# A change to a kernel

A Trainium2 kernel in raw Bass. Each change is traced through the code before it is run; then its result is given, and at the end why.

## The kernel

This version passes the check below. Parts that the changes do not touch are left out, as marked.

~~~python
from contextlib import ExitStack
import concourse.bass as bass
from concourse import mybir
ALU = mybir.AluOpType
ACT = mybir.ActivationFunctionType
AX_X = mybir.AxisListType.X
F32 = mybir.dt.float32
F32R = mybir.dt.float32r
F16 = mybir.dt.float16
BF16 = mybir.dt.bfloat16
U32 = mybir.dt.uint32
P = 128
TB = 4
RAW_SLOTS = 6
EARLY_SLOTS = 1
AHEAD = 4
WT_SLOTS = 12
TP_BANKS = 3
TURN_SLOTS = 4
TURN_LEAD, HIGH_LEAD, LOW_LEAD = 5, 4, 4
LOW_SHARE = 3
REFILL = 12
GATE_FROM, UP_FROM, DOWN_UNTIL = 1, 33, 3
GATE_EVERY, UP_EVERY, DOWN_EVERY = 3, 4, 2
ATT_SLOTS = 4
PROBS_BY, VALUES_BY = 3, 1
LEAD = 3
EPS = 1e-5
MASKED = -1e30
def plan_blocks(n_ctx, n_kv, n_q):
    blocks = [("ctx", i) for i in range(n_ctx)]
    others = [(kind, i) for i in range(n_kv) for kind in "kv"]
    assert len(others) == AHEAD
    for g in range(AHEAD):
        blocks += [others[g], ("q", g)]
    for g in range(AHEAD, n_q):
        blocks += [("dense", g - AHEAD), ("q", g)]
    return blocks + [("dense", g) for g in range(n_q - AHEAD, n_q)]
def perceiver_layer_kernel(nc: bass.Bass, x, ctx_in, w_qkv, w_dense, w_gate, w_up, w_down, out):
    _, S, D = x.shape
    SK = ctx_in.shape[1]
    HD = w_dense.shape[1]
    M = w_gate.shape[0]
    DH = 128
    KVD = (w_qkv.shape[0] - HD) // 2
    KVH = KVD // DH
    G = HD // KVD
    BW = TB * P
    assert S == P and D == BW and G == TB and SK % BW == 0 and M % (4 * 64) == 0
    SCALE = float(DH) ** -0.5
    NCTX, NKV, NQ = SK // BW, KVD // BW, HD // BW
    BLOCKS = plan_blocks(NCTX, NKV, NQ)
    NB = len(BLOCKS)
    EARLY_BLOCKS = RAW_SLOTS + EARLY_SLOTS
    NU = NB * TB
# ... lines 56 to 62 left out
    PC_IN = D // 4 // 64
    PC_DN = M // 4 // 64
    JG, JD = M // 32, D // 32
    NF = -(-PC_DN // 2)
    with ExitStack() as ctx:
        def sb(name, shape, dt=F32):
            return ctx.enter_context(nc.sbuf_tensor(name, shape, dt))
        def sem(name):
            return ctx.enter_context(nc.semaphore(name))
        raw = sb("raw", [P, RAW_SLOTS, TB, BW])
# ... lines 73 to 76 left out
        x_sb = sb("x_sb", [P, D])
        x1_sb = sb("x1_sb", [P, D])
        xn_sb = sb("xn_sb", [P, D])
        xT_hi = sb("xT_hi", [P, TB, P], F32R)
        xT_lo = sb("xT_lo", [P, TB, P], F32R)
        kT = sb("kT", [P, KVH, P])
        v_hi = sb("v_hi", [P, KVH, P], F32R)
        v_lo = sb("v_lo", [P, KVH, P], F32R)
        qk_sb = sb("qk_sb", [P, BW])
        qT = sb("qT", [P, G * P])
        p_sb = sb("p_sb", [P, G, P])
        pT_hi = sb("pT_hi", [P, G * P], F32R)
        pT_lo = sb("pT_lo", [P, G * P], F32R)
        aT_hi = sb("aT_hi", [P, ATT_SLOTS, G, P], F32R)
        aT_lo = sb("aT_lo", [P, ATT_SLOTS, G, P], F32R)
        ident = sb("ident", [P, P])
        ident_b = sb("ident_b", [P, P], BF16)
        mask = sb("mask", [P, G, P], BF16)
        stats = sb("stats", [P, 3, 2, 6])
        mv = sb("mv", [P, 3, 2])
        rstd = sb("rstd", [P, 3])
        var_eps = sb("var_eps", [P, 3])
        minus_half = sb("minus_half", [P, 1])
        x_max = sb("x_max", [P, NCTX])
        x_negmax = sb("x_negmax", [P, 2])
        x_sum = sb("x_sum", [P, NCTX])
        x_tot = sb("x_tot", [P, 2])
        s_max = sb("s_max", [P, NQ, G])
        s_negmax = sb("s_negmax", [P, NQ, G])
        s_sum = sb("s_sum", [P, NQ, G])
        s_inv = sb("s_inv", [P, NQ, G])
        flat = ffn_wt[:].rearrange("p a b -> p (a b)")
        xp_sb = flat[:, 0:SK].rearrange("p (b n) -> p b n", b=NCTX)
        xpT_sb = flat[:, SK:2 * SK].rearrange("p (b n) -> p b n", b=NCTX)
        early = flat[:, 2 * SK:2 * SK + EARLY_SLOTS * TB * BW].rearrange("p (s t n) -> p s t n", s=EARLY_SLOTS, t=TB)
        def raw_slot(b):
            if b < EARLY_BLOCKS:
                return b, (raw[:, b] if b < RAW_SLOTS else early[:, b - RAW_SLOTS]), None
            if b == NB - 1:
                return raw_slot(NB - 5)[0], raw[:, raw_slot(NB - 5)[0]], NB - 5
            s = (b - EARLY_BLOCKS) % RAW_SLOTS
            return s, raw[:, s], (b - EARLY_BLOCKS if b < EARLY_BLOCKS + RAW_SLOTS else b - RAW_SLOTS)
        def raw_count(b):
            before = raw_slot(b)[2]
            parts = 4 if by_dve[TB * b] else 0 if b == 0 else 1
            return 16 * parts + (0 if before is None else raw_count(before))
        GROW = M * 2
        area = raw[:].rearrange("p s t n -> p (s t n)")
        down_blocks = (NB - 7, NB - 6)
        down_at = raw_slot(down_blocks[0])[0] * TB * BW
        down_raw = area[:, down_at:down_at + GROW]
        x2_sb, out_sb = area[:, 0:D], area[:, D:2 * D]
        x3T_hi, x3T_lo = (area[:, n * D:n * D + D // 2].bitcast(F16).rearrange("p (c t) -> p c t", c=TB)
                          for n in (2, 3))
        silu_sb = [area[:, (4 + f) * D:(5 + f) * D] for f in range(NF)]
        h_sb = [area[:, (8 + f) * D:(9 + f) * D] for f in range(NF)]
        assert 12 * D <= down_at and raw_slot(down_blocks[1])[0] == raw_slot(down_blocks[0])[0] + 1
        assert 2 * PC_DN + 2 * NF <= 2 * WT_SLOTS and 2 * NF <= WT_SLOTS
        down_w = [wt_hi[:, k] if k < WT_SLOTS else wt_lo[:, 2 * NF + k - WT_SLOTS] for k in range(2 * PC_DN)]
        hT_hi, hT_lo = wt_lo[:, 0:NF], wt_lo[:, NF:2 * NF]
        bank = [ctx.enter_context(nc.psum_tensor(f"bank{i}", [P, BW], F32)) for i in range(8)]
        tp = bank[0:TP_BANKS]
        x_scores = bank[3:3 + NCTX]
        norm_bank = [[bank[7], bank[6]], [bank[5], bank[6]], [bank[5], bank[6]]]
        x_half = [bank[7][:, 0:D // 2], bank[3][:, 0:D // 2]]
        scores, xpose, att_out, dense = bank[4:8]
        dense_last = bank[3]
        def proj_bank(n):
            return dense if n % 2 == 0 and n < 2 * NKV + AHEAD else bank[3]
        raw_landed = [sem(f"raw_landed{i}") for i in range(EARLY_BLOCKS)]
        ctx0_landed = [sem(f"ctx0_landed{c}") for c in range(TB)]
        x_landed = sem("x_landed")
        ffn_landed = [sem(f"ffn_landed{i}") for i in range(3)]
        out_stored = sem("out_stored")
        consts_ready = sem("consts_ready")
        unit_transposed = sem("unit_transposed")
        unit_turned = sem("unit_turned")
        hi_ready = sem("hi_ready")
        turned_hi_ready = sem("turned_hi_ready")
        shared_lo_ready = sem("shared_lo_ready")
        lo_ready = sem("lo_ready")
        turned_lo_ready = sem("turned_lo_ready")
        unit_used = sem("unit_used")
        dense_half = sem("dense_half")
        var_ready = sem("var_ready")
        rstd_ready = sem("rstd_ready")
        norm_ready = sem("norm_ready")
        normT_ready = sem("normT_ready")
        xpose_ready = sem("xpose_ready")
        normT_hi_ready = sem("normT_hi_ready")
        normT_lo_ready = sem("normT_lo_ready")
        qkT_ready = sem("qkT_ready")
        x_negmax_ready = sem("x_negmax_ready")
        x_exp_ready = sem("x_exp_ready")
        x_pT_ready = sem("x_pT_ready")
        x_pT_copied = sem("x_pT_copied")
        x_pv_done = sem("x_pv_done")
        qk_copied = sem("qk_copied")
        v_hi_ready = sem("v_hi_ready")
        v_lo_ready = sem("v_lo_ready")
        scored = sem("scored")
        negmax_ready = sem("negmax_ready")
        exp_ready = sem("exp_ready")
        inv_ready = sem("inv_ready")
        probs_ready = sem("probs_ready")
        pT_ready = sem("pT_ready")
        pT_hi_ready = sem("pT_hi_ready")
        pT_lo_ready = sem("pT_lo_ready")
        att_ready = sem("att_ready")
        aT_hi_ready = sem("aT_hi_ready")
        aT_lo_ready = sem("aT_lo_ready")
        dve_done = sem("dve_done")
        ffn_wt_ready = [sem(f"ffn_wt_ready{i}") for i in range(3)]
        gate_ready = sem("gate_ready")
        up_ready = sem("up_ready")
        silu_ready = sem("silu_ready")
        h_ready = sem("h_ready")
        hT_ready = sem("hT_ready")
# ... lines 195 to 199 left out
        def block_src(kind, i):
            if kind == "dense":
                return w_dense[:, i * BW:(i + 1) * BW].rearrange("(t p) n -> p t n", p=P)
            return ctx_in[0][i * BW:(i + 1) * BW].rearrange("(t p) n -> p t n", p=P)
        def wait_lo(eng, u):
            signal = shared_lo_ready if shared[u] else turned_lo_ready if by_dve[u] else lo_ready
            eng.wait_ge(signal, nth_low[u] + 1)
        def quadrant_src(kind, i, q):
            rows = {"q": w_qkv[0:HD], "k": w_qkv[HD:HD + KVD], "v": w_qkv[HD + KVD:]}[kind]
            return rows[i * BW:(i + 1) * BW, q * P:(q + 1) * P].rearrange("(j b) d -> b j d", b=32)
        def wait_block_used(eng, b):
            if by_dve[TB * b]:
                eng.wait_ge(unit_turned, nth[TB * b + TB - 1] + 1)
            else:
                eng.wait_ge(unit_transposed, nth[TB * b + TB - 1] + 1)
# ... lines 215 to 221 left out
        PROJ = [k for k in BLOCKS if k[0] in "kvq"]
        QK = [k for k in PROJ if k[0] != "v"]
        COPY, XPOSE, SCORE, EXP, INVERSE, PROBS, VALUES = range(7)
# ... lines 225 to 240 left out
        X_AHEAD = NCTX * TB + TURN_SLOTS
        PV_AHEAD = NCTX * TB + WT_SLOTS
        STEPS = range(NCTX * TB, NU)
        AFTER_NORM = [0, NCTX]
        def ahead(step, lead):
            return max(step + lead + 1, PV_AHEAD + lead - HIGH_LEAD + (step - STEPS[0]) * REFILL // 16)
        def due(step, stage):
            return [k for k in PROJ if when.get((k, stage)) == step]
# ... lines 249 to 261 left out
            def load_ffn(w, i):
                pc = ffn_pc[w]
                dst = ffn_raw[w].bitcast(F16).rearrange("p (j d) -> p j d", j=ffn_j[w])
                src = ffn_dram[w][:, i * pc * 64:(i + 1) * pc * 64].rearrange("(j b) d -> b j d", b=32)
                sp.dma_start(dst[32 * i:32 * i + 32], src).then_inc(ffn_landed[w], 16)
# ... lines 267 to 300 left out
        CONSTS = 7
        @block.gpsimd
        def _(pool):
            def inverse_root(k):
                pool.wait_ge(var_ready, k + 1)
                nc.gpsimd.tensor_tensor(rstd[:, k:k + 1], var_eps[:, k:k + 1], minus_half[:],
                                        ALU.pow).then_inc(rstd_ready, 1)
# ... lines 308 to 318 left out
            def lows_to(n):
                for u in range(done[0], min(n, NU)):
                    if by_dve[u] and not shared[u]:
                        pool.wait_ge(turned_hi_ready, nth[u] + 1)
                        nc.gpsimd.tensor_tensor(wt_lo[:, u % WT_SLOTS, :], turned[:, nth[u] % TURN_SLOTS, :],
                                                wt_hi[:, u % WT_SLOTS, :].bitcast(F32),
                                                ALU.subtract).then_inc(turned_lo_ready, 1)
                done[0] = max(done[0], min(n, NU))
# ... lines 327 to 339 left out
        def _(pe):
            done = [0]
            def transposes_to(n):
                for u in range(done[0], min(n, NU)):
                    if by_dve[u]:
                        continue
                    b, c = divmod(u, TB)
                    slot, src, _ = raw_slot(b)
                    tp_bank = tp[nth[u] % TP_BANKS]
                    if b == 0:
                        pe.wait_ge(ctx0_landed[c], 16)
                    elif c == 0:
                        pe.wait_ge(raw_landed[slot], raw_count(b))
                    if nth[u] >= TP_BANKS:
                        wait_lo(pe, tp_units[nth[u] - TP_BANKS])
                    for t in range(TB):
                        last = nc.tensor.transpose(tp_bank[:, t * P:(t + 1) * P],
                                                   src[:, t, c * P:(c + 1) * P], ident[:])
                    last.then_inc(unit_transposed, 1)
                done[0] = max(done[0], min(n, NU))
            def transpose4(dst, tile_of, signal):
                for t in range(TB):
                    last = nc.tensor.transpose(dst[:, t * P:(t + 1) * P], tile_of(t), ident[:])
                last.then_inc(signal, 1)
            def transpose_norm(k):
                for n in range(2):
                    pe.wait_ge(norm_ready, 2 * k + n + 1)
                    for t in range(2):
                        last = nc.tensor.transpose(norm_bank[k][n][:, t * P:(t + 1) * P],
                                                   xn_sb[:, (2 * n + t) * P:(2 * n + t + 1) * P], ident[:])
                    last.then_inc(normT_ready, 1)
            def left(n):
                kind, i = PROJ[n]
                if kind == "v":
                    pe.wait_ge(v_lo_ready, i + 1)
                else:
                    pe.wait_ge(qk_copied, QK.index(PROJ[n]) + 1)
            def product(u):
                b, c = divmod(u, TB)
                kind, i = BLOCKS[b]
                first, final = c == 0, c == TB - 1
                if kind == "dense":
                    hi, lo, dst = aT_hi[:, i % ATT_SLOTS, c, :], aT_lo[:, i % ATT_SLOTS, c, :], dense
                    first, final = first and i == 0, final and i == NQ - 1
                    if c == 0:
                        pe.wait_ge(aT_lo_ready, i + 1)
                    if first:
                        left(2 * NKV + AHEAD - 2)
                elif kind == "ctx":
                    hi, lo, dst = xT_hi[:, c, :], xT_lo[:, c, :], x_scores[i]
                else:
                    n = PROJ.index((kind, i))
                    hi, lo, dst = xT_hi[:, c, :], xT_lo[:, c, :], proj_bank(n)
                    if c == 0 and n >= 2:
                        left(n - 1 if proj_bank(n) is proj_bank(n - 1) else n - 2)
                wait_lo(pe, u)
                w_hi, w_lo = wt_hi[:, u % WT_SLOTS, :], wt_lo[:, u % WT_SLOTS, :]
                if b in AFTER_NORM:
                    k = AFTER_NORM.index(b)
                    pe.wait_ge(normT_hi_ready, 2 * k + c // 2 + 1)
                    nc.tensor.matmul(dst[:], hi, w_hi, start=first, stop=False)
                    nc.tensor.matmul(dst[:], hi, w_lo, start=False, stop=False)
                    if c == TB - 1:
                        for t in range(TB):
                            pe.wait_ge(normT_lo_ready, 2 * k + t // 2 + 1)
                            w_hi = wt_hi[:, (u - c + t) % WT_SLOTS, :]
                            nc.tensor.matmul(dst[:], xT_lo[:, t, :], w_hi, start=False,
                                             stop=(t == TB - 1)).then_inc(unit_used, 1)
                elif b == NB - 1:
                    s = slice(0, BW // 2)
                    nc.tensor.matmul(dst[:, s], hi, w_hi[:, s], start=False, stop=False)
                    nc.tensor.matmul(dst[:, s], hi, w_lo[:, s], start=False, stop=False)
                    mm = nc.tensor.matmul(dst[:, s], lo, w_hi[:, s], start=False, stop=final)
                    if c == TB - 1:
                        mm.then_inc(dense_half, 1)
                        s = slice(BW // 2, BW)
                        for t in range(TB):
                            hi, lo = aT_hi[:, i % ATT_SLOTS, t, :], aT_lo[:, i % ATT_SLOTS, t, :]
                            w_hi, w_lo = wt_hi[:, (u - c + t) % WT_SLOTS, s], wt_lo[:, (u - c + t) % WT_SLOTS, s]
                            nc.tensor.matmul(dense_last[:, s], hi, w_hi, start=(t == 0), stop=False)
                            nc.tensor.matmul(dense_last[:, s], hi, w_lo, start=False, stop=False)
                            nc.tensor.matmul(dense_last[:, s], lo, w_hi, start=False,
                                             stop=(t == TB - 1)).then_inc(unit_used, 1)
                else:
                    nc.tensor.matmul(dst[:], hi, w_hi, start=first, stop=False)
                    nc.tensor.matmul(dst[:], hi, w_lo, start=False, stop=False)
                    nc.tensor.matmul(dst[:], lo, w_hi, start=False, stop=final).then_inc(unit_used, 1)
            pe.wait_ge(consts_ready, CONSTS)
            transposes_to(1)
            transpose_norm(0)
            for u in range(NCTX * TB):
                transposes_to(u + LEAD + 1)
                product(u)
            for b in range(NCTX):
                pe.wait_ge(x_exp_ready, b + 1)
                transpose4(x_scores[b], lambda t: xp_sb[:, b, t * P:(t + 1) * P], x_pT_ready)
            for b in range(NCTX):
                pe.wait_ge(x_pT_copied, b + 1)
                last = b == NCTX - 1
                for n, t in ([(n, t) for n in range(2) for t in range(TB)] if last else
                             [(n, t) for t in range(TB) for n in range(2)]):
                    mm = nc.tensor.matmul(x_half[n], xpT_sb[:, b, t * P:(t + 1) * P],
                                          raw[:, b, t, n * D // 2:(n + 1) * D // 2],
                                          start=(b == 0 and t == 0), stop=(last and t == TB - 1))
                    if t == TB - 1 and (last or n == 1):
                        mm.then_inc(x_pv_done, 1)
            transpose_norm(1)
            transposed = {"qk": 0, "probs": 0}
            def xpose_left():
                if transposed["qk"] > 0:
                    pe.wait_ge(qkT_ready, transposed["qk"])
                if transposed["probs"] > 0:
                    pe.wait_ge(pT_lo_ready, transposed["probs"])
            def transpose_qk(j):
                pe.wait_ge(qk_copied, j + 1)
                xpose_left()
                transposed["qk"] += 1
                transpose4(xpose, lambda t: qk_sb[:, t * P:(t + 1) * P], xpose_ready)
            def score(g):
                pe.wait_ge(qkT_ready, QK.index(("q", g)) + 1)
                if g >= 1:
                    pe.wait_ge(exp_ready, G * g)
                nc.tensor.matmul(scores[:], ident_b[:], mask[:].rearrange("p g t -> p (g t)"),
                                 start=True, stop=False)
                for h in range(G):
                    s = slice(h * P, (h + 1) * P)
                    mm = nc.tensor.matmul(scores[:, s], qT[:, s], kT[:, g, :], start=False, stop=(h == G - 1))
                mm.then_inc(scored, 1)
            def transpose_probs(g):
                pe.wait_ge(probs_ready, g + 1)
                xpose_left()
                transposed["probs"] += 1
                transpose4(xpose, lambda t: p_sb[:, t, :], pT_ready)
            def values(g):
                pe.wait_ge(pT_lo_ready, g + 1)
                if g % TB == 0:
                    pe.wait_ge(v_lo_ready, g // TB + 1)
                if g >= 1:
                    pe.wait_ge(aT_lo_ready, g)
                nc.tensor.matmul(att_out[:], v_hi[:, g, :], pT_hi[:], start=True, stop=False)
                nc.tensor.matmul(att_out[:], v_hi[:, g, :], pT_lo[:], start=False, stop=False)
                nc.tensor.matmul(att_out[:], v_lo[:, g, :], pT_hi[:], start=False, stop=True).then_inc(att_ready, 1)
            for step in STEPS:
                transposes_to(step + LEAD + 1)
# ... lines 484 to 498 left out
            def gate_up(f):
                n = 64 * groups[f]
                if f == 0:
                    for w in range(2):
                        pe.wait_ge(ffn_wt_ready[w], ffn_ops[w])
                if f == NF - 1:
                    pe.wait_ge(h_ready, 1)
                for w, dst, signal in ((0, gate_bank[f], gate_ready), (1, up_bank[f], up_ready)):
                    view = ffn_wt[:, ffn_place[w], :].bitcast(F16).rearrange("p (c i m h) -> p c i m h", c=PC_IN, i=4, h=2)
                    o = dst[:, 0:4 * n].rearrange("p (i m) -> p i m", i=4)
                    for part in (x3T_hi, x3T_lo):
                        for c in range(TB):
                            if f == 0 and w == 0:
                                pe.wait_ge(normT_hi_ready if part is x3T_hi else normT_lo_ready, 4 + c // 2 + 1)
                            mv_w = view[:, c // 2, :, 128 * f:128 * f + n, c % 2]
                            mm = nc.tensor.matmul(o, part[:, c, :], mv_w, start=(part is x3T_hi and c == 0),
                                                  stop=(part is x3T_lo and c == TB - 1))
                    mm.then_inc(signal, 1)
            def transpose_h(f):
                pe.wait_ge(h_ready, f + 1)
                if f >= 2:
                    pe.wait_ge(hT_lo_ready, f - 1)
                for t in range(2 * groups[f]):
                    last = nc.tensor.transpose(hT_bank[f][:, t * P:(t + 1) * P], h_sb[f][:, t * P:(t + 1) * P], ident[:])
                last.then_inc(hT_ready, 1)
            def down(f):
                pe.wait_ge(hT_lo_ready, f + 1)
                for t in range(2 * groups[f]):
                    k = 4 * f + t
                    pe.wait_ge(down_w_ready, k + 1)
                    nc.tensor.matmul(dense[:], hT_hi[:, f, t * P:(t + 1) * P], down_w[k], start=(k == 0), stop=False)
                    mm = nc.tensor.matmul(dense[:], hT_lo[:, f, t * P:(t + 1) * P], down_w[k], start=False,
                                          stop=(k == 2 * PC_DN - 1))
                if f == NF - 1:
                    mm.then_inc(down_done, 1)
            for f in range(NF + 2):
                if f < NF:
# ... lines 536 to 541 left out
        def _(act):
            done = [0]
            def high(u, src, signal):
                if u >= WT_SLOTS:
                    act.wait_ge(unit_used, u - WT_SLOTS + 1)
                nc.scalar.activation(wt_hi[:, u % WT_SLOTS, :], src, ACT.Copy).then_inc(signal, 1)
            def highs_to(n):
                for u in range(done[0], min(n, NU)):
                    if not by_dve[u]:
                        act.wait_ge(unit_transposed, nth[u] + 1)
                        high(u, tp[nth[u] % TP_BANKS][:], hi_ready)
                done[0] = max(done[0], min(n, NU))
            turns_done = [0]
            def turned_highs_to(n):
                for u in range(turns_done[0], min(n, NU)):
                    if by_dve[u]:
                        act.wait_ge(unit_turned, nth[u] + 1)
                        high(u, turned[:, nth[u] % TURN_SLOTS, :], turned_hi_ready)
                turns_done[0] = max(turns_done[0], min(n, NU))
            def norm_high(k, dst):
                for n in range(2):
                    act.wait_ge(normT_ready, 2 * k + n + 1)
                    nc.scalar.activation(dst[:, 2 * n:2 * n + 2, :].rearrange("p c t -> p (c t)"),
                                         norm_bank[k][n][:, 0:2 * P], ACT.Copy).then_inc(normT_hi_ready, 1)
            highs_to(1)
            norm_high(0, xT_hi)
            for u in range(NCTX * TB):
                highs_to(u + LEAD + 1)
            act.wait_ge(x_negmax_ready, 1)
            for b in range(NCTX):
                nc.scalar.activation(xp_sb[:, b, :], x_scores[b][:], ACT.Exp, bias=x_negmax[:, 0:1],
                                     accum_out=x_sum[:, b:b + 1]).then_inc(x_exp_ready, 1)
            turned_highs_to(PV_AHEAD)
            norm_high(1, xT_hi)
            for step in STEPS:
                for kind, i in due(step, COPY):
                    act.wait_ge(unit_used, last_unit[kind, i] + 1)
                    if PROJ[0] == (kind, i):
                        act.wait_ge(rstd_ready, 2)
                    src = proj_bank(PROJ.index((kind, i)))
                    if kind == "v":
                        nc.scalar.activation(v_hi[:, TB * i:TB * i + TB, :].rearrange("p h e -> p (h e)"), src[:],
                                             ACT.Copy, scale=rstd[:, 1:2]).then_inc(v_hi_ready, 1)
                    else:
                        j = QK.index((kind, i))
                        if j >= 1:
                            act.wait_ge(xpose_ready, j)
                        nc.scalar.activation(qk_sb[:], src[:], ACT.Copy, scale=rstd[:, 1:2]).then_inc(qk_copied, 1)
                highs_to(step + LEAD + 1)
                for kind, i in due(step, XPOSE):
                    if kind == "v":
                        continue
                    act.wait_ge(xpose_ready, QK.index((kind, i)) + 1)
                    if kind == "k":
                        dst = kT[:, TB * i:TB * i + TB, :].rearrange("p h t -> p (h t)")
                    else:
                        dst = qT[:]
                        if i >= 1:
                            act.wait_ge(scored, i)
                    nc.scalar.activation(dst, xpose[:], ACT.Copy).then_inc(qkT_ready, 1)
                for kind, i in due(step, EXP):
                    if kind != "q":
                        continue
                    act.wait_ge(negmax_ready, i + 1)
                    if i >= 1:
                        act.wait_ge(pT_ready, i)
                    for h in range(G):
                        nc.scalar.activation(p_sb[:, h, :], scores[:, h * P:(h + 1) * P], ACT.Exp,
                                             bias=s_negmax[:, i, h:h + 1], scale=SCALE,
                                             accum_out=s_sum[:, i, h:h + 1]).then_inc(exp_ready, 1)
                for kind, i in due(step, PROBS):
                    if kind != "q":
                        continue
                    act.wait_ge(pT_ready, i + 1)
                    if i >= 1:
                        act.wait_ge(att_ready, i)
                    nc.scalar.activation(pT_hi[:], xpose[:], ACT.Copy).then_inc(pT_hi_ready, 1)
                for kind, i in due(step, VALUES):
                    if kind != "q":
                        continue
                    act.wait_ge(att_ready, i + 1)
                    if i >= ATT_SLOTS:
                        act.wait_ge(unit_used, last_unit["dense", i - ATT_SLOTS] + 1)
                    nc.scalar.activation(aT_hi[:, i % ATT_SLOTS].rearrange("p h t -> p (h t)"), att_out[:],
                                         ACT.Copy).then_inc(aT_hi_ready, 1)
                turned_highs_to(ahead(step, HIGH_LEAD))
            act.wait_ge(unit_transposed, nth[NU - 1] + 1)
            norm_high(2, x3T_hi)
            act.wait_ge(ffn_wt_ready[2], ffn_ops[2])
            view = ffn_wt[:, ffn_place[2], :].bitcast(F16).rearrange("p (c n h) -> p c h n", c=PC_DN, h=2)
            def down_weights(k0, k1):
                for k in range(k0, min(k1, 2 * PC_DN)):
                    nc.scalar.activation(down_w[k], view[:, k // 2, k % 2, :], ACT.Copy).then_inc(down_w_ready, 1)
            down_weights(0, 7)
            for f in range(NF + 1):
                if f < NF:
                    n = 256 * groups[f]
                    act.wait_ge(gate_ready, f + 1)
                    nc.scalar.activation(silu_sb[f][:, 0:n], gate_bank[f][:, 0:n], ACT.Silu).then_inc(silu_ready, 1)
                if f >= 1:
                    n = 256 * groups[f - 1]
                    act.wait_ge(hT_ready, f)
                    nc.scalar.activation(hT_hi[:, f - 1, 0:n], hT_bank[f - 1][:, 0:n], ACT.Copy).then_inc(hT_hi_ready, 1)
                down_weights(7 + 3 * f, 10 + 3 * f)
        @block.vector
        def _(dve):
            chain = [0]
            def link(ins):
                chain[0] += 1
                ins.then_inc(dve_done, 1)
                dve.wait_ge(dve_done, chain[0])
            done = [0]
            turns_done = [0]
            def turns_to(n):
                for u in range(turns_done[0], min(n, NU)):
                    if not by_dve[u]:
                        continue
                    b, c = divmod(u, TB)
                    slot, src, _ = raw_slot(b)
                    if c == 0:
                        dve.wait_ge(raw_landed[slot], raw_count(b))
                    if nth[u] >= TURN_SLOTS:
                        wait_lo(dve, turned_units[nth[u] - TURN_SLOTS])
                    part = src.rearrange("p t n -> p (t n)").rearrange("p (j d) -> p j d", d=P)[:, :, 32 * c:32 * c + 32]
                    nc.vector.transpose(turned[:, nth[u] % TURN_SLOTS, :].rearrange("p (j b) -> p j b", b=32),
                                        part).then_inc(unit_turned, 1)
                turns_done[0] = max(turns_done[0], min(n, NU))
            def low(u, src):
                nc.vector.tensor_tensor(wt_lo[:, u % WT_SLOTS, :], src, wt_hi[:, u % WT_SLOTS, :].bitcast(F32),
                                        ALU.subtract).then_inc(shared_lo_ready if by_dve[u] else lo_ready, 1)
            def lows_to(n):
                for u in range(done[0], min(n, NU)):
                    if not by_dve[u]:
                        dve.wait_ge(hi_ready, nth[u] + 1)
                        low(u, tp[nth[u] % TP_BANKS][:])
                done[0] = max(done[0], min(n, NU))
            shared_done = [0]
            def shared_lows_to(n):
                for u in range(shared_done[0], min(n, NU)):
                    if shared[u]:
                        dve.wait_ge(turned_hi_ready, nth[u] + 1)
                        low(u, turned[:, nth[u] % TURN_SLOTS, :])
                shared_done[0] = max(shared_done[0], min(n, NU))
            def paired(v, c):
                return v.rearrange("p (i c a h) -> p c h i a", i=4, c=c, h=2)
            def chunked(v, c):
                return v.rearrange("p (c h i a) -> p c h i a", c=c, h=2, i=4)
            def half_stats(k, n, src):
                nc.vector.bn_stats(stats[:, k, n, :], src[:, n * D // 2:(n + 1) * D // 2]).then_inc(dve_done, 1)
                chain[0] += 1
            def variance(k):
                dve.wait_ge(dve_done, chain[0])
                link(nc.vector.bn_aggr(mv[:, k, :], stats[:, k, :, :]))
                nc.vector.tensor_scalar(var_eps[:, k:k + 1], mv[:, k, 1:2], EPS, None, ALU.add).then_inc(var_ready, 1)
            def norm(k, src):
                variance(k)
                dve.wait_ge(rstd_ready, k + 1)
                for n in range(2):
                    s = slice(n * D // 2, (n + 1) * D // 2)
                    dst, part = xn_sb[:, s], src[:, s]
                    if k == 2:
                        dst, part = chunked(xn_sb[:], PC_IN)[:, n], paired(src, PC_IN)[:, n]
                    nc.vector.tensor_scalar(dst, part, mv[:, k, 0:1], rstd[:, k:k + 1], ALU.subtract,
                                            ALU.mult).then_inc(norm_ready, 1)
            def norm_low(k, dst, hi):
                for n in range(2):
                    dve.wait_ge(normT_hi_ready, 2 * k + n + 1)
                    h = slice(2 * n, 2 * n + 2)
                    nc.vector.tensor_tensor(dst[:, h, :].rearrange("p c t -> p (c t)"), norm_bank[k][n][:, 0:2 * P],
                                            hi[:, h, :].rearrange("p c t -> p (c t)"),
                                            ALU.subtract).then_inc(normT_lo_ready, 1)
            def ffn_transpose(w, n):
                if n == 0:
                    dve.wait_ge(ffn_landed[w], 64)
                    if w >= 1:
                        dve.wait_ge(ffn_wt_ready[w - 1], ffn_ops[w - 1])
                j0, j1 = n * ffn_step_j[w], (n + 1) * ffn_step_j[w]
                pc = ffn_pc[w]
                src = ffn_raw[w].bitcast(U32)[:, j0 * pc * 32:j1 * pc * 32]
                dst = ffn_wt[:, ffn_place[w], :].bitcast(U32).rearrange("p (c j b) -> p j c b", c=pc, b=32)[:, j0:j1]
                nc.vector.transpose(dst, src.rearrange("p (j c a) -> p j c a", c=pc, a=32)).then_inc(ffn_wt_ready[w], 1)
            dve.wait_ge(x_landed, 16)
            for n in range(2):
                half_stats(0, n, x_sb)
            norm(0, x_sb[:])
            lows_to(1)
            norm_low(0, xT_lo, xT_hi[:].bitcast(F32))
            for u in range(NCTX * TB):
                lows_to(u + LEAD + 1)
                if u % TB == TB - 1:
                    b = u // TB
                    dve.wait_ge(unit_used, u + 1)
                    nc.vector.tensor_reduce(x_max[:, b:b + 1], x_scores[b][:], AX_X, ALU.max).then_inc(dve_done, 1)
                    chain[0] += 1
            dve.wait_ge(dve_done, chain[0])
            link(nc.vector.tensor_reduce(x_negmax[:, 1:2], x_max[:], AX_X, ALU.max))
            nc.vector.tensor_scalar(x_negmax[:, 0:1], x_negmax[:, 1:2], -1.0, None, ALU.mult).then_inc(x_negmax_ready, 1)
            turns_to(X_AHEAD)
            for b in range(NCTX):
                dve.wait_ge(x_pT_ready, b + 1)
                nc.vector.tensor_copy(xpT_sb[:, b, :], x_scores[b][:]).then_inc(x_pT_copied, 1)
            link(nc.vector.tensor_reduce(x_tot[:, 0:1], x_sum[:], AX_X, ALU.add))
            link(nc.vector.reciprocal(x_tot[:, 1:2], x_tot[:, 0:1]))
            for u in range(X_AHEAD, PV_AHEAD):
                shared_lows_to(u - TURN_SLOTS + 1)
                turns_to(u + 1)
            shared_lows_to(PV_AHEAD)
            for n in range(2):
                s = slice(n * D // 2, (n + 1) * D // 2)
                dve.wait_ge(x_pv_done, NCTX + n)
                link(nc.vector.scalar_tensor_tensor(out=x1_sb[:, s], in0=x_half[n], scalar=x_tot[:, 1:2],
                                                    in1=x_sb[:, s], op0=ALU.mult, op1=ALU.add))
                half_stats(1, n, x1_sb)
            dve.wait_ge(dve_done, chain[0])
            link(nc.vector.bn_aggr(mv[:, 1, :], stats[:, 1, :, :]))
            for n in range(2):
                nc.vector.tensor_scalar(xn_sb[:].rearrange("p (c i a) -> p c i a", c=TB, i=4)[:, 2 * n:2 * n + 2],
                                        x1_sb[:].rearrange("p (i c a) -> p c i a", i=4, c=TB)[:, 2 * n:2 * n + 2],
                                        mv[:, 1, 0:1], None, ALU.subtract).then_inc(norm_ready, 1)
            nc.vector.tensor_scalar(var_eps[:, 1:2], mv[:, 1, 1:2], EPS, None, ALU.add).then_inc(var_ready, 1)
            norm_low(1, xT_lo, xT_hi[:].bitcast(F32))
            for step in STEPS:
                lows_to(step + LEAD + 1)
                for kind, i in due(step, COPY):
                    if kind == "v":
                        dve.wait_ge(v_hi_ready, i + 1)
                        s = slice(TB * i, TB * i + TB)
                        nc.vector.scalar_tensor_tensor(
                            out=v_lo[:, s, :].rearrange("p h e -> p (h e)"),
                            in0=proj_bank(PROJ.index((kind, i)))[:], scalar=rstd[:, 1:2],
                            in1=v_hi[:, s, :].rearrange("p h e -> p (h e)").bitcast(F32),
                            op0=ALU.mult, op1=ALU.subtract).then_inc(v_lo_ready, 1)
                for kind, i in due(step, SCORE):
                    if kind != "q":
                        continue
                    dve.wait_ge(scored, i + 1)
                    link(nc.vector.tensor_reduce(s_max[:, i, :], scores[:].rearrange("p (g t) -> p g t", g=G),
                                                 AX_X, ALU.max))
                    nc.vector.tensor_scalar(s_negmax[:, i, :], s_max[:, i, :], -SCALE, None,
                                            ALU.mult).then_inc(negmax_ready, 1)
                if step in ffn_at:
                    ffn_transpose(*ffn_at[step])
                for kind, i in due(step, INVERSE):
                    if kind != "q":
                        continue
                    dve.wait_ge(exp_ready, G * (i + 1))
                    nc.vector.reciprocal(s_inv[:, i, :], s_sum[:, i, :]).then_inc(inv_ready, 1)
                for kind, i in due(step, PROBS):
                    if kind != "q":
                        continue
                    dve.wait_ge(pT_hi_ready, i + 1)
                    nc.vector.tensor_tensor(pT_lo[:], xpose[:], pT_hi[:].bitcast(F32), ALU.subtract)\
                        .then_inc(pT_lo_ready, 1)
                for kind, i in due(step, VALUES):
                    if kind != "q":
                        continue
                    dve.wait_ge(aT_hi_ready, i + 1)
                    nc.vector.tensor_tensor(aT_lo[:, i % ATT_SLOTS].rearrange("p h t -> p (h t)"), att_out[:],
                                            aT_hi[:, i % ATT_SLOTS].rearrange("p h t -> p (h t)").bitcast(F32),
# ... lines 801 to 803 left out
            s = slice(D // 2, D)
            dve.wait_ge(dense_half, 1)
            nc.vector.tensor_tensor(x2_sb, dense[:], x1_sb[:], ALU.add).then_inc(dve_done, 1)
            chain[0] += 1
            dve.wait_ge(dve_done, chain[0])
            half_stats(2, 0, x2_sb)
            dve.wait_ge(unit_used, NU)
            link(nc.vector.tensor_tensor(x2_sb[:, s], x2_sb[:, s], dense_last[:, s], ALU.add))
            half_stats(2, 1, x2_sb)
            norm(2, x2_sb)
            norm_low(2, x3T_lo, x3T_hi)
            for f in range(NF + 1):
                if f < NF:
                    n = 256 * groups[f]
                    dve.wait_ge(silu_ready, f + 1)
                    dve.wait_ge(up_ready, f + 1)
                    c = groups[f]
                    for k in range(c):
                        last = nc.vector.tensor_tensor(chunked(h_sb[f][:, 0:n], c)[:, k],
                                                       paired(up_bank[f][:, 0:n], c)[:, k],
                                                       paired(silu_sb[f][:, 0:n], c)[:, k], ALU.mult)
                    last.then_inc(h_ready, 1)
                if f >= 1:
                    n = 256 * groups[f - 1]
                    dve.wait_ge(hT_hi_ready, f)
                    nc.vector.tensor_tensor(hT_lo[:, f - 1, 0:n], hT_bank[f - 1][:, 0:n],
                                            hT_hi[:, f - 1, 0:n].bitcast(F32), ALU.subtract).then_inc(hT_lo_ready, 1)
            dve.wait_ge(down_done, 1)
            nc.vector.tensor_tensor(out_sb, dense[:], x2_sb, ALU.add).then_inc(result_ready, 1)
_INS = ["x", "ctx_4096", "L0_attn_w_qkv", "L0_attn_w_dense", "L0_ffn_W_gate", "L0_ffn_W_up", "L0_ffn_W_down"]
def kernel(**inputs):
# ... lines 835 to 839 left out
    for name in _INS:
        a = np.ascontiguousarray(inputs[name])
        arrays[f"in_{name}"] = a
        args.append(nc.dram_tensor(f"in_{name}", a.shape, mybir.dt.from_np(a.dtype), kind="ExternalInput").ap())
    out = nc.dram_tensor("out", inputs["x"].shape, F32, kind="ExternalOutput").ap()
# ... lines 845 to 848 left out
~~~

## The check

Each version is built for the chip and then run in the instruction-level simulator with its race detector on. The run must end, and the outputs must be finite and agree with the reference within bounds. A version can fail by a data race, a semaphore race, a deadlock, NaN or inf, wrong values, a read of memory that it has not written, or a refusal by the build. The simulator fills memory that was never written with NaN and refuses most reads of bytes that still belong to an earlier tile.

## Change 1, to the kernel above

~~~diff
--- before.py
+++ after.py
@@ -98,9 +98,12 @@
         var_eps = sb("var_eps", [P, 3])
         minus_half = sb("minus_half", [P, 1])
         x_max = sb("x_max", [P, NCTX])
+        x_runmax = sb("x_runmax", [P, 2])
         x_negmax = sb("x_negmax", [P, 2])
+        x_shrink = sb("x_shrink", [P, 1])
         x_sum = sb("x_sum", [P, NCTX])
         x_tot = sb("x_tot", [P, 2])
+        x_scale = sb("x_scale", [P, 2])
         s_max = sb("s_max", [P, NQ, G])
         s_negmax = sb("s_negmax", [P, NQ, G])
         s_sum = sb("s_sum", [P, NQ, G])
@@ -138,7 +141,7 @@
         tp = bank[0:TP_BANKS]
         x_scores = bank[3:3 + NCTX]
         norm_bank = [[bank[7], bank[6]], [bank[5], bank[6]], [bank[5], bank[6]]]
-        x_half = [bank[7][:, 0:D // 2], bank[3][:, 0:D // 2]]
+        x_early, x_late = bank[7], bank[3]
         scores, xpose, att_out, dense = bank[4:8]
         dense_last = bank[3]
         def proj_bank(n):
@@ -170,6 +173,8 @@
         x_exp_ready = sem("x_exp_ready")
         x_pT_ready = sem("x_pT_ready")
         x_pT_copied = sem("x_pT_copied")
+        x_last_copied = sem("x_last_copied")
+        x_shrink_ready = sem("x_shrink_ready")
         x_pv_done = sem("x_pv_done")
         qk_copied = sem("qk_copied")
         v_hi_ready = sem("v_hi_ready")
@@ -427,22 +432,33 @@
             pe.wait_ge(consts_ready, CONSTS)
             transposes_to(1)
             transpose_norm(0)
+            def transpose_x_probs(b):
+                pe.wait_ge(x_exp_ready, b + 1)
+                transpose4(x_scores[b], lambda t: xp_sb[:, b, t * P:(t + 1) * P], x_pT_ready)
+            def early_values(b):
+                pe.wait_ge(x_pT_copied, b + 1)
+                for t in range(TB):
+                    mm = nc.tensor.matmul(x_early[:], xpT_sb[:, b, t * P:(t + 1) * P], raw[:, b, t, :],
+                                          start=(b == 0 and t == 0), stop=(b == NCTX - 2 and t == TB - 1))
+                mm.then_inc(x_pv_done, 1)
+            def late_values(b):
+                pe.wait_ge(x_last_copied, 1)
+                for n in range(2):
+                    s = slice(n * D // 2, (n + 1) * D // 2)
+                    for t in range(TB):
+                        mm = nc.tensor.matmul(x_late[:, s], xpT_sb[:, b, t * P:(t + 1) * P], raw[:, b, t, s],
+                                              start=(t == 0), stop=(t == TB - 1))
+                    mm.then_inc(x_pv_done, 1)
             for u in range(NCTX * TB):
                 transposes_to(u + LEAD + 1)
                 product(u)
-            for b in range(NCTX):
-                pe.wait_ge(x_exp_ready, b + 1)
-                transpose4(x_scores[b], lambda t: xp_sb[:, b, t * P:(t + 1) * P], x_pT_ready)
-            for b in range(NCTX):
-                pe.wait_ge(x_pT_copied, b + 1)
-                last = b == NCTX - 1
-                for n, t in ([(n, t) for n in range(2) for t in range(TB)] if last else
-                             [(n, t) for t in range(TB) for n in range(2)]):
-                    mm = nc.tensor.matmul(x_half[n], xpT_sb[:, b, t * P:(t + 1) * P],
-                                          raw[:, b, t, n * D // 2:(n + 1) * D // 2],
-                                          start=(b == 0 and t == 0), stop=(last and t == TB - 1))
-                    if t == TB - 1 and (last or n == 1):
-                        mm.then_inc(x_pv_done, 1)
+                if u >= NCTX * TB - (NCTX - 1):
+                    transpose_x_probs(u - (NCTX * TB - (NCTX - 1)))
+            for b in range(NCTX - 2):
+                early_values(b)
+            transpose_x_probs(NCTX - 1)
+            early_values(NCTX - 2)
+            late_values(NCTX - 1)
             transpose_norm(1)
             transposed = {"qk": 0, "probs": 0}
             def xpose_left():
@@ -567,10 +583,19 @@
             norm_high(0, xT_hi)
             for u in range(NCTX * TB):
                 highs_to(u + LEAD + 1)
+            def x_exp(b, m):
+                nc.scalar.activation(xp_sb[:, b, :], x_scores[b][:], ACT.Exp, bias=x_negmax[:, m:m + 1],
+                                     accum_out=x_sum[:, b:b + 1]).then_inc(x_exp_ready, 1)
             act.wait_ge(x_negmax_ready, 1)
-            for b in range(NCTX):
-                nc.scalar.activation(xp_sb[:, b, :], x_scores[b][:], ACT.Exp, bias=x_negmax[:, 0:1],
-                                     accum_out=x_sum[:, b:b + 1]).then_inc(x_exp_ready, 1)
+            for b in range(NCTX - 1):
+                x_exp(b, 0)
+            for b in range(NCTX - 1):
+                act.wait_ge(x_pT_ready, b + 1)
+                nc.scalar.activation(xpT_sb[:, b, :], x_scores[b][:], ACT.Copy).then_inc(x_pT_copied, 1)
+            act.wait_ge(x_negmax_ready, 2)
+            x_exp(NCTX - 1, 1)
+            nc.scalar.activation(x_shrink[:], x_runmax[:, 0:1], ACT.Exp,
+                                 bias=x_negmax[:, 1:2]).then_inc(x_shrink_ready, 1)
             turned_highs_to(PV_AHEAD)
             norm_high(1, xT_hi)
             for step in STEPS:
@@ -733,24 +758,37 @@
                     dve.wait_ge(unit_used, u + 1)
                     nc.vector.tensor_reduce(x_max[:, b:b + 1], x_scores[b][:], AX_X, ALU.max).then_inc(dve_done, 1)
                     chain[0] += 1
-            dve.wait_ge(dve_done, chain[0])
-            link(nc.vector.tensor_reduce(x_negmax[:, 1:2], x_max[:], AX_X, ALU.max))
-            nc.vector.tensor_scalar(x_negmax[:, 0:1], x_negmax[:, 1:2], -1.0, None, ALU.mult).then_inc(x_negmax_ready, 1)
+                    if b < NCTX - 2:
+                        continue
+                    m = b - (NCTX - 2)
+                    dve.wait_ge(dve_done, chain[0])
+                    if m == 0:
+                        link(nc.vector.tensor_reduce(x_runmax[:, 0:1], x_max[:, 0:NCTX - 1], AX_X, ALU.max))
+                    else:
+                        link(nc.vector.tensor_tensor(x_runmax[:, 1:2], x_runmax[:, 0:1], x_max[:, b:b + 1], ALU.max))
+                    nc.vector.tensor_scalar(x_negmax[:, m:m + 1], x_runmax[:, m:m + 1], -1.0, None,
+                                            ALU.mult).then_inc(x_negmax_ready, 1)
             turns_to(X_AHEAD)
-            for b in range(NCTX):
-                dve.wait_ge(x_pT_ready, b + 1)
-                nc.vector.tensor_copy(xpT_sb[:, b, :], x_scores[b][:]).then_inc(x_pT_copied, 1)
-            link(nc.vector.tensor_reduce(x_tot[:, 0:1], x_sum[:], AX_X, ALU.add))
-            link(nc.vector.reciprocal(x_tot[:, 1:2], x_tot[:, 0:1]))
+            dve.wait_ge(x_pT_ready, NCTX)
+            nc.vector.tensor_copy(xpT_sb[:, NCTX - 1, :], x_scores[NCTX - 1][:]).then_inc(x_last_copied, 1)
+            link(nc.vector.tensor_reduce(x_tot[:, 0:1], x_sum[:, 0:NCTX - 1], AX_X, ALU.add))
+            dve.wait_ge(x_shrink_ready, 1)
+            link(nc.vector.scalar_tensor_tensor(out=x_tot[:, 1:2], in0=x_tot[:, 0:1], scalar=x_shrink[:],
+                                                in1=x_sum[:, NCTX - 1:NCTX], op0=ALU.mult, op1=ALU.add))
+            link(nc.vector.reciprocal(x_scale[:, 1:2], x_tot[:, 1:2]))
+            link(nc.vector.tensor_tensor(x_scale[:, 0:1], x_scale[:, 1:2], x_shrink[:], ALU.mult))
             for u in range(X_AHEAD, PV_AHEAD):
                 shared_lows_to(u - TURN_SLOTS + 1)
                 turns_to(u + 1)
             shared_lows_to(PV_AHEAD)
+            dve.wait_ge(x_pv_done, NCTX - 1)
+            link(nc.vector.scalar_tensor_tensor(out=x1_sb[:], in0=x_early[:], scalar=x_scale[:, 0:1],
+                                                in1=x_sb[:], op0=ALU.mult, op1=ALU.add))
             for n in range(2):
                 s = slice(n * D // 2, (n + 1) * D // 2)
                 dve.wait_ge(x_pv_done, NCTX + n)
-                link(nc.vector.scalar_tensor_tensor(out=x1_sb[:, s], in0=x_half[n], scalar=x_tot[:, 1:2],
-                                                    in1=x_sb[:, s], op0=ALU.mult, op1=ALU.add))
+                link(nc.vector.scalar_tensor_tensor(out=x1_sb[:, s], in0=x_late[:, s], scalar=x_scale[:, 1:2],
+                                                    in1=x1_sb[:, s], op0=ALU.mult, op1=ALU.add))
                 half_stats(1, n, x1_sb)
             dve.wait_ge(dve_done, chain[0])
             link(nc.vector.bn_aggr(mv[:, 1, :], stats[:, 1, :, :]))
~~~

### Trace

1. The hunks, in order.
 - Allocations: `x_runmax` [P,2], `x_shrink` [P,1] and `x_scale` [P,2] in SBUF, five fp32 columns.
 - Banks: `x_half` (bank 7 and bank 3, one half of D each) becomes `x_early` = bank 7 and `x_late` = bank 3, both whole banks.
 - Semaphores: `x_last_copied` and `x_shrink_ready` are added.
 - PE: `transpose_x_probs` moves into the product loop; values split into `early_values` and `late_values`.
 - ACT: exps for all blocks but the last use column 0 of `x_negmax`; ACT makes the early `xpT_sb` copies; then the last exp and `x_shrink`.
 - DVE: two maxima, one copy, rescaled totals, and x1 in three combines.

2. Sizes. D = 512. `x_scores = bank[3:3 + NCTX]`, and the norm uses banks 5 to 7. NCTX = 4 gives scores in banks 3, 4, 5, 6 and is used below; 2048 context rows. The input shape is not printed, so this value is inferred. The new SBUF columns hold 20 bytes per partition.

3. Does the moved transpose deadlock PE against ACT? NCTX*TB = 16, so `u >= 13` gives b = 0, 1, 2 at u = 13, 14, 15. At u = 13 PE has called `transposes_to(17)` and then waits `x_exp_ready` 1. ACT must first finish `highs_to(19)`. Units 16 to 18 belong to block 4, ("k",0). The `by_dve` definition is left out, but `turns_to(X_AHEAD)` with X_AHEAD = 20 and four turn slots, and `quadrant_src` covering q, k and v, show them turned by DVE, which `highs_to` skips. Unit 15 is transposed at PE u = 12 and needs only `unit_used` 4 for its slot. ACT can therefore reach the exps.

4. The first maximum: DVE at u = 11 waits `unit_used` 12, reduces bank 5, then waits for the chain. It reduces `x_max[:, 0:3]` into `x_runmax[:, 0:1]` with a link and raises `x_negmax_ready` to 1. PE passes product(11) without a probability transpose. Unit 15's tp bank needs the low of unit 12, which DVE does at u = 9. No cycle appears.

5. The last maximum: DVE at u = 12 supplies low 15, so PE can do product(15). Transposes at u = 13 and 14 wait only on exps 0 and 1, which use maximum 1. DVE at u = 15 waits `unit_used` 16, reduces bank 6, and raises `x_negmax_ready` to 2. ACT waits for `x_pT_ready` 1, 2, 3, all reached by u = 15, then for 2. Closed.

6. Are transposes in place over scores safe? `transpose_x_probs(b)` waits `x_exp_ready` b+1, after ACT's read of that bank, and the negated maximum orders DVE's reduction before that exp. ACT's copy waits `x_pT_ready` b+1. PE may be writing bank 4 while ACT copies bank 3, or bank 6 in product(14): different banks. For block 3, the exp follows DVE's reduction of bank 6, and DVE's copy waits `x_pT_ready` 4.

7. Operands. `x_shrink` is exp(old maximum minus new maximum), reading `x_runmax[:, 0:1]` and `x_negmax[:, 1:2]`, both complete when `x_negmax_ready` is 2. `x_sum[:, 0:3]` is complete because `x_pT_ready` 4 implies `x_exp_ready` 4. DVE waits `x_shrink_ready` before using the factor. Total = sum·shrink + last sum; scale 0 = shrink/total; scale 1 = 1/total. The algebra matches the old softmax. Each dependent DVE pair has a link between, which matters because the Trainium skill's VectorE page says the drain alone does not make a same-engine read after write safe.

8. Bank 7 as `x_early`: its norm use ended before product(3), which waited `normT_lo_ready` 2. `early_values(0)` starts one group and block 2 stops it, raising `x_pv_done` to 1, 2, 3. DVE reads it at `x_pv_done >= 3` while PE moves on to bank 3. The next projection into bank 7 needs `normT_hi_ready`, which follows DVE's norm and hence that read. Closed.

9. Bank 3 as `x_late`: ACT's copy out of it finished before `x_pT_copied` 1, which PE waited for. PE runs four matmuls for n = 0 into columns 0:256 and increments `x_pv_done` to 4. With no wait in between it runs four matmuls for n = 1 into columns 256:512 and raises it to 5. Each half has `start=(t == 0)`. The second start clears bits of the whole bank, but half 0 is complete and its data stay.

10. When does DVE read half 0? `dve.wait_ge(x_pv_done, NCTX + n)` with n = 0 passes at 4, then `in0=x_late[:, s]` reads bank 3, columns 0:256, all partitions. Is PE held off bank 3 until then, or DVE held until 5? No printed line does either. PE's next wait is in `transpose_norm(1)`, after the n = 1 matmuls. Before the change the halves were in bank 7 and bank 3, so this early wait was harmless. The Trainium skill's PSUM page states that a TensorE write and a VectorE read of one bank and quadrant collide even at disjoint columns.

11. Could timing hide it? After `x_last_copied` DVE still has the totals, up to eight turned units and the full-width early combine, while PE needs only eight matmuls. PE may well be finished by then, but that is duration, not order. A detector using semaphore order finds the pair; one looking only at overlap or at exact bytes may not.

12. Other consumers of `x_pv_done`: the values remain 1 to 5 and match the same raw slots as before. The raw refill waits are partly left out; their counts keep their meaning. In-place `x1_sb` halves follow the linked early combine, and the statistics of half 0 touch other columns than the second late combine.

13. Weighing: deadlock, values and uninitialised reads close. The remaining fault is bank 3, written by PE for the second half while DVE is allowed to read the first at count 4. It is unordered on every schedule, though actual overlap is only possible. The forecast is a PSUM bank conflict, with some chance that it goes unreported.

Verdict before the run: it fails with a data race (chance of passing: 30 in 100).

### Result

The version failed with a data race.

~~~text
PsumBankConflict: PSUM bank conflict (core 0): DVE READ(bank3) and the earlier PE WRITE(bank3) both use PSUM bank 3, partitions 0-31, and nothing orders them: the earlier instruction is PE instruction #152 and engine DVE is only synchronized with PE instructions through #148.
Prior Instruction I-471 :  PE Matmult out=[dt.float32@bank3_set+256:[[512, 128], [1, 256]]] in=[dt.float32@raw_set+7936:[[12288, 128], [1, 256]], dt.float32@ffn_wt_set+3968:[[10752, 128], [1, 128]]] start_tensor_calc=False stop_tensor_calc=True tile_size=(128, 128) tile_position=(0, 0)  update:S[x_pv_done]++1
Current Instruction I-1967 : DVE TensorScalarPtr wait:S[x_pv_done]>=4 out=[dt.float32@x1_sb_set:[[512, 128], [1, 256]]] in=[dt.float32@bank3_set:[[512, 128], [1, 256]], dt.float32@x_scale_set+1:[[2, 128], [1, 1]], dt.float32@x1_sb_set:[[512, 128], [1, 256]]] op0=AluOpType.mult reverse0=False op1=AluOpType.add reverse1=False apply_transpose=False is_tensor_scalar_addr=False is_scalar_tensor_tensor=True is_tensor_tensor_scan=False negate_second_output=False  update:S[dve_done]++1
~~~

## Trying a fix

Step 10 found this: I-1967 reads `bank3_set` after `x_pv_done` >= 4, while I-471 writes `bank3_set+256` and PE's synchronized point is #148, not #152. The halves need separate banks; bank 4, idle by then, keeps the early first-half read, which waiting for 5 would give up.

~~~diff
--- before.py
+++ after.py
@@ -142,5 +142,6 @@
         x_scores = bank[3:3 + NCTX]
         norm_bank = [[bank[7], bank[6]], [bank[5], bank[6]], [bank[5], bank[6]]]
-        x_early, x_late = bank[7], bank[3]
+        x_early = bank[7]
+        x_late = [bank[3][:, 0:D // 2], bank[4][:, 0:D // 2]]
         scores, xpose, att_out, dense = bank[4:8]
         dense_last = bank[3]
@@ -447,5 +448,5 @@
                     s = slice(n * D // 2, (n + 1) * D // 2)
                     for t in range(TB):
-                        mm = nc.tensor.matmul(x_late[:, s], xpT_sb[:, b, t * P:(t + 1) * P], raw[:, b, t, s],
+                        mm = nc.tensor.matmul(x_late[n], xpT_sb[:, b, t * P:(t + 1) * P], raw[:, b, t, s],
                                               start=(t == 0), stop=(t == TB - 1))
                     mm.then_inc(x_pv_done, 1)
@@ -788,5 +789,5 @@
                 s = slice(n * D // 2, (n + 1) * D // 2)
                 dve.wait_ge(x_pv_done, NCTX + n)
-                link(nc.vector.scalar_tensor_tensor(out=x1_sb[:, s], in0=x_late[:, s], scalar=x_scale[:, 1:2],
+                link(nc.vector.scalar_tensor_tensor(out=x1_sb[:, s], in0=x_late[n], scalar=x_scale[:, 1:2],
                                                     in1=x1_sb[:, s], op0=ALU.mult, op1=ALU.add))
                 half_stats(1, n, x1_sb)
~~~

DVE reads bank 3 while PE writes bank 4, so the pair no longer meets. The risk is bank 4's neighbours: ACT's copy from it precedes `x_pT_copied` 2, which PE awaits in `early_values(1)`, and the first `score` follows `transpose_norm(1)`, whose `norm_ready` waits follow both late reads. Counts and allocations stay the same. A fault hidden behind this stop, likely in left-out refill waits, is the main remaining doubt. Chance of passing: 88 in 100.

The patched version passed the check.

The run confirms that bank 4 for the second half ends the conflict and that `x_late[n]` on both sides breaks nothing the check sees; it was not run on a chip. The patch cures the fault and keeps the early read and all of the change but the one bank shared by the late halves. The cause says "PE's synchronized point is #148"; in the message DVE is synchronized with PE through #148. Waiting for count 5 before both halves would also order the pair, so separate banks were not the only cure.

## Why change 1 failed

The deciding rule is that accesses by two engines to one bank and quadrant need an order even at disjoint columns; the Trainium skill's PSUM page states it. On a chip, the page gives `PSUM_COLLISION` and mostly wrong reads whenever the two accesses overlap. Whether timing makes them overlap here was not run.

The trace in hindsight. The trace's forecast was right, by the right cause, and step 10 decided it. The result settles step 11's doubt about the detector, which reports the missing order at disjoint columns. The printed raw offset also confirms step 2's inferred NCTX = 4: 7936 = 3·2048 + 3·512 + 256, which is block 3, t = 3, second half.

Step 3 rested on an inference about the left-out `by_dve`, and step 12 on partly left-out refill waits. The trace named no second fault, and the patched version's pass shows none that the check detects.

To carry over. When a change moves two products that are awaited by separate counts into the same quadrants of one PSUM bank, check whether the first count lets the reader in while TensorE still writes the other columns. Disjoint columns do not separate them; another bank or a wait for the later count does.
